# A change to a kernel

A Trainium2 kernel in Tile for eight cores. Each change is traced through the code before it is run; then its result is given, and at the end why.

## The inputs

From the reference program:

~~~python
kernel_name = 'mk_adj_preln_d2_adj_r2_bf4812'
~~~

The reference program's inputs, by name, type and shape, before any split over the cores:

~~~text
x: bfloat16 [8192, 128]
adj: bfloat16 [8192, 8192]
L0_gnn_h: bfloat16 [8192, 128]
L1_gnn_W_msg: bfloat16 [128, 128]
L1_gnn_b_msg: bfloat16 [128]
L1_gnn_W_ih: bfloat16 [384, 128]
L1_gnn_W_hh: bfloat16 [384, 128]
L1_gnn_b_ih: bfloat16 [384]
L1_gnn_b_hh: bfloat16 [384]
~~~

## The kernel

This version passes the check below.

~~~python
from concourse import mybir
from concourse.replica_groups import get_cc_xor_peer_info
BF = mybir.dt.bfloat16
F32 = mybir.dt.float32
ACT = mybir.ActivationFunctionType
ALU = mybir.AluOpType
ENG = mybir.EngineType
CORES = ("core_a", "core_b", "hbm")
def input_shard_spec():
    return {"adj": (CORES, None), "x": (CORES, None), "L0_gnn_h": (CORES, None)}
def kernel(tc, ins, outs):
    nc = tc.nc
    adj, x, h = ins["adj"], ins["x"], ins["L0_gnn_h"]
    out = outs[0]
    def rows(ap):
        return ap.rearrange("(p t) f -> p (t f)", t=8)
    adj_v = adj.rearrange("(m b e) (R q k) -> b R e q m k", m=128, b=4, e=2, R=8, q=4)
    out_v = out.rearrange("(R p t) f -> p R (t f)", R=8, p=128, t=8)
    with (
        tc.sbuf_pool(name="big", bufs=1) as big,
        tc.sbuf_pool(name="land", bufs=7) as land,
        tc.sbuf_pool(name="const", bufs=1) as cp,
        tc.sbuf_pool(name="work", bufs=2) as wp,
        tc.sbuf_pool(name="gates", bufs=2) as gp,
        tc.psum_pool(name="psl1", bufs=1) as psl1,
        tc.psum_pool(name="psl0", bufs=2) as psl0,
        tc.psum_pool(name="psg", bufs=1) as psg,
        tc.psum_pool(name="pst", bufs=2) as pst,
    ):
        T = [big.tile([128, 32, 256], F32, name=f"T{b}") for b in range(4)]
        H0 = [big.tile([128, 8, 256], BF, name=f"H0_{k}") for k in range(4)]
        M1 = [big.tile([128, 8, 128], BF, name=f"M1_{t}") for t in range(8)]
        PIECES = [(0, slice(0, 128)), (1, slice(0, 128)), (2, slice(0, 128)), (3, slice(0, 96))]
        PIECES += [(3, slice(96, 128))]
        Y = [H0[b] for b in range(4)]
        xo = cp.tile([128, 8, 128], BF, name="xo")
        x_rows = rows(x)
        for k in range(2):
            nc.sync.dma_start(
                out=xo[:, 4 * k : 4 * k + 4, :].rearrange("p t f -> p (t f)"), in_=x_rows[:, 512 * k : 512 * k + 512]
            )
        ho = cp.tile([128, 8, 128], BF, name="ho")
        h0 = cp.tile([128, 8, 128], BF, name="h0")
        eps = cp.tile([128, 1], F32, name="eps")
        warm = cp.tile([128, 1], F32, name="warm")
        def stats(src, n, tag):
            st = wp.tile([128, n, 6], F32, name=f"st{tag}")
            mv = wp.tile([128, n, 2], F32, name=f"mv{tag}")
            for t in range(n):
                nc.vector.bn_stats(out=st[:, t, :], in_=src[:, t, :])
            for t in range(n):
                nc.vector.bn_aggr(out=mv[:, t, :], in_=st[:, t, :])
            return mv
        with (
            tc.collective(
                replica_groups=[list(range(8))], shared_outs=[t[:] for t in H0 + M1], sems=17
            ) as cc,
            tc.manual_schedule(engines={ENG.PE, ENG.DVE, ENG.Activation, ENG.Pool, ENG.SP}),
        ):
            def gather(k, dst, src):
                n = cc.remote_dma_broadcast_einops(dst, src, remote_sem=cc.sems[k], repeat="R p c -> S p R c")
                cc.wait_inc(cc.sems[k], n, acquire=[dst])
            def to_rank0(k, dst, ps, src):
                for arm in tc.SwitchCoreId([ENG.Pool]):
                    me = arm.logical % 8
                    masks = [
                        get_cc_xor_peer_info(arm.logical - me + r, r, node_id_4=arm.node_id_4).peer_dma_mask
                        for r in range(8)
                    ]
                    peer = get_cc_xor_peer_info(arm.logical, me, node_id_4=arm.node_id_4)
                    cc.remote_dma(
                        dst[ps, me, :], src, remote_sem=cc.sems[k], pid=peer.peer_pid,
                        routing_id=peer.peer_routing_id, dma_engine_mask=peer.peer_dma_mask,
                    )
                    if me == 0:
                        cc.wait_inc(cc.sems[k], sum(bin(m).count("1") for m in masks), acquire=[dst[ps]])
            def load(k):
                t, R = divmod(k, 8)
                b, e = divmod(t, 2)
                A = land.tile([128, 4, 256], BF, name="A")
                nc.sync.dma_start(out=A[:], in_=adj_v[b, R, e])
                nc.vector.transpose(
                    out=T[b][:, 4 * R : 4 * R + 4, 128 * e : 128 * e + 128].rearrange("p c (r s) -> p s c r", s=4),
                    in_=A[:].rearrange("p s k -> p (s k)").bitcast(F32).rearrange("p (s r c) -> p s c r", s=4, c=4),
                )
            nc.vector.memset(eps[:], 1e-5)
            nc.vector.memset(warm[:], 1.0)
            nc.scalar.activation(warm[:], warm[:], ACT.Sqrt)
            def ln0_stats(k):
                mv = stats(xo[:, 2 * k : 2 * k + 2, :], 2, f"a{k}")
                sd = wp.tile([128, 2], F32, name=f"sd{k}")
                nc.scalar.activation(sd[:], mv[:, :, 1], ACT.Sqrt, bias=eps[:])
                return mv, sd
            def ln0_apply(k, mv, sd):
                rs = wp.tile([128, 2], F32, name=f"rs{k}")
                nc.vector.reciprocal(out=rs[:], in_=sd[:])
                hk = h0[:, 2 * k : 2 * k + 2, :]
                if k % 2 == 0:
                    for t in range(2):
                        nc.vector.tensor_scalar(
                            out=hk[:, t, :], in0=xo[:, 2 * k + t, :], scalar1=mv[:, t, 0:1], scalar2=rs[:, t : t + 1],
                            op0=ALU.subtract, op1=ALU.mult,
                        )
                    nc.vector.tensor_scalar_max(out=hk, in0=hk, scalar1=0.0)
                else:
                    nn = wp.tile([128, 2], F32, name=f"nn{k}")
                    nc.vector.scalar_tensor_tensor(
                        out=nn[:], in0=mv[:, :, 0], scalar=-1.0, in1=rs[:], op0=ALU.mult, op1=ALU.mult
                    )
                    for t in range(2):
                        nc.scalar.activation(
                            hk[:, t, :], xo[:, 2 * k + t, :], ACT.Relu, bias=nn[:, t : t + 1], scale=rs[:, t : t + 1]
                        )
                gather(k, H0[k][:], hk.rearrange("p t f -> p (t f)"))
            s0, s1 = ln0_stats(0), ln0_stats(1)
            ln0_apply(0, *s0)
            s2 = ln0_stats(2)
            ln0_apply(1, *s1)
            s3 = ln0_stats(3)
            ln0_apply(2, *s2)
            ln0_apply(3, *s3)
            nc.scalar.activation(warm[:], warm[:], ACT.Sigmoid)
            wn = cp.tile([128, 8, 128], BF, name="wn")
            wt = cp.tile([128, 8, 128], BF, name="wt")
            bias = cp.tile([128, 4], F32, name="bias")
            idf = cp.tile([128, 128], F32, name="idf")
            idb = cp.tile([128, 128], BF, name="idb")
            nc.gpsimd.memset(idf[:], 0.0)
            nc.gpsimd.affine_select(
                out=idf[:], in_=idf[:], compare_op=ALU.not_equal, fill=1.0, base=0,
                pattern=[[-1, 128]], channel_multiplier=1,
            )
            nc.gpsimd.memset(wn[:, 7, :], 0.0)
            def side_loads(k):
                if k == 5:
                    nc.sync.dma_start(out=wn[:, 0, :], in_=ins["L1_gnn_W_msg"][:, :])
                if k in (8, 32):
                    lo = 512 * (k // 32)
                    nc.sync.dma_start(
                        out=ho[:].rearrange("p t f -> p (t f)")[:, lo : lo + 512], in_=rows(h)[:, lo : lo + 512]
                    )
                if k == 64:
                    for c in range(4):
                        for t, nm in ((1, "L1_gnn_W_ih"), (4, "L1_gnn_W_hh")):
                            nc.sync.dma_start(
                                out=wn[32 * c : 32 * c + 32, t : t + 3, :].rearrange("r t (a s) -> r (t a) s", s=32),
                                in_=ins[nm][:, 32 * c : 32 * c + 32].rearrange("(a r) s -> r a s", r=32),
                            )
                    nc.sync.dma_start(out=wn[0:3, 7, :], in_=ins["L1_gnn_b_ih"].rearrange("(o p) -> o p", o=3))
                    nc.sync.dma_start(out=wn[3:6, 7, :], in_=ins["L1_gnn_b_hh"].rearrange("(o p) -> o p", o=3))
                    nc.sync.dma_start(out=wn[6:7, 7, :], in_=ins["L1_gnn_b_msg"].rearrange("(o p) -> o p", o=1))
            wmT = wt[:, 0, :]
            wihT = [wt[:, 1 + i, :] for i in range(3)]
            whhT = [wt[:, 4 + i, :] for i in range(3)]
            bcol = cp.tile([128, 7], F32, name="bcol")
            b_r, b_z = bias[:, 0:1], bias[:, 1:2]
            b_in, b_hn, b_msg = bcol[:, 2:3], bcol[:, 5:6], bcol[:, 6:7]
            def weight_transposes(ts):
                for t in ts:
                    tp = pst.tile([128, 512], F32, name="tp")
                    tpb = tp[:].bitcast(BF)[:, 0:128]
                    nc.tensor.transpose(tpb, wn[:, t, :], idb[:])
                    if t < 7:
                        nc.scalar.copy(out=wt[:, t, :], in_=tpb)
                    else:
                        nc.scalar.copy(out=bcol[:], in_=tpb[:, 0:7])
                if 7 in ts:
                    nc.gpsimd.tensor_add(out=bias[:, 0:2], in0=bcol[:, 0:2], in1=bcol[:, 3:5])
            base = cp.tile([128, 8, 128], F32, name="base")
            x1 = base
            h1 = cp.tile([128, 8, 128], BF, name="h1")
            h1T = cp.tile([128, 8, 128], BF, name="h1T")
            acc1t = [psl1.tile([128, 512], F32, name=f"acc1_{b}") for b in range(2)]
            acc1 = [acc1t[b % 2][:, (b // 2) * 256 : (b // 2) * 256 + 256] for b in range(4)]
            def adjT(b, R, c, e):
                return T[b][:, 4 * R + c, :].bitcast(BF).rearrange("p (i e)->p i e", e=2)[:, :, e]
            def l0_mm(t, R, acc, js):
                b, e = divmod(t, 2)
                for j in js:
                    nc.tensor.matmul(
                        acc[:, 0:128], lhsT=adjT(b, R, j // 2, j % 2)[:, e * 128 : e * 128 + 128],
                        rhs=H0[j // 2][:, R, (j % 2) * 128 : (j % 2) * 128 + 128],
                        start=(R == 0 and j == 0), stop=(R == 7 and j == 7), skip_group_check=True,
                    )
            mhalf = cp.tile([128, 1], F32, name="mhalf")
            nc.gpsimd.memset(mhalf[:], -0.5)
            def post(t, acc):
                xt = x1[:, t, :]
                nc.vector.scalar_tensor_tensor(
                    out=xt, in0=acc[:, 0:128], scalar=0.9, in1=xt, op0=ALU.mult, op1=ALU.add
                )
                mv = stats(x1[:, t : t + 1, :], 1, "b")
                ve = wp.tile([128, 1], F32, name="ve")
                nc.vector.tensor_scalar_add(out=ve[:], in0=mv[:, 0, 1:2], scalar1=1e-5)
                rp = wp.tile([128, 1], F32, name="rp")
                nc.gpsimd.tensor_tensor(out=rp[:], in0=ve[:], in1=mhalf[:], op=ALU.pow)
                nm = wp.tile([128, 1], F32, name="nm")
                nc.vector.tensor_scalar_mul(out=nm[:], in0=mv[:, 0, 0:1], scalar1=-1.0)
                nn = wp.tile([128, 1], F32, name="nn")
                nc.gpsimd.tensor_mul(out=nn[:], in0=nm[:], in1=rp[:])
                nc.scalar.activation(h1[:, t, :], xt, ACT.Relu, bias=nn[:], scale=rp[:])
            def m_tr(t):
                tp = pst.tile([128, 512], F32, name="tp")
                tpb = tp[:].bitcast(BF)[:, 0:128]
                nc.tensor.transpose(tpb, h1[:, t, :], idb[:])
                nc.scalar.copy(out=h1T[:, t, :], in_=tpb)
            def m_mm(t):
                mp = pst.tile([128, 512], F32, name="tp")
                nc.tensor.matmul(mp[:, 0:128], lhsT=h1T[:, t, :], rhs=wmT, start=True, stop=True)
                m = wp.tile([128, 128], BF, name="m")
                nc.scalar.copy(out=m[:], in_=mp[:, 0:128])
                gather(4 + t, M1[t][:], m[:])
            opened = set()
            def l1_mm(t, b, es, half, ps=slice(0, 128), last=False):
                c, e = divmod(t, 2)
                o = acc1_v[b][:, es, ps]
                for R in range(4 * half, 4 * half + 4):
                    nc.tensor.matmul(
                        o, lhsT=M1[t][:, R, :], rhs=adjT(b, R, c, e).rearrange("k (e p) -> k e p", e=2)[:, es, ps],
                        start=(b % 2 not in opened), stop=(last and R == 4 * half + 3), skip_group_check=True,
                    )
                    opened.add(b % 2)
            BOTH = slice(0, 2)
            acc1_v = [acc1[b].rearrange("f (e p) -> f e p" if b < 3 else "f (p e) -> f e p", e=2) for b in range(4)]
            class Piece:
                def __init__(self, i):
                    self.i = i
                    self.b, self.ps = PIECES[i]
                    self.n = self.ps.stop - self.ps.start
                    self.hT = h1T[:, 2 * self.b : 2 * self.b + 2, self.ps]
                    self.zh, self.p1 = zhp[i % 2]
                def gate(self, nm, dt=F32):
                    return gp.tile([128, 2, 128], dt, name=nm)[:, :, self.ps]
                def last(self, half):
                    l1_mm(7, self.b, BOTH, half, self.ps, half == 1)
                def relu(self):
                    self.msg = wp.tile([128, 2, self.n], BF, name=f"msg{self.n}")
                    nc.scalar.activation(self.msg[:], acc1_v[self.b][:, :, self.ps], ACT.Relu, bias=b_msg)
                def pre(self):
                    pool, names = (psg, ("ga", "gb")) if self.i % 2 == 0 else (psl0, ("acc0", "acc0"))
                    ga, gb = [pool.tile([128, 512], F32, name=nm) for nm in names]
                    n = self.n
                    self.g = g = [
                        gt[:, o : o + 2 * n].rearrange("f (e p) -> f e p", e=2)
                        for gt, o in ((ga, 0), (ga, 2 * n), (gb, 0), (gb, 2 * n))
                    ]
                    for k, first in ((0, True), (1, False), (3, True)):
                        nc.tensor.matmul(
                            g[k], lhsT=whhT[min(k, 2)], rhs=self.hT, start=first, stop=False, skip_group_check=True
                        )
                def gates(self):
                    for k in (0, 2, 1):
                        nc.tensor.matmul(
                            self.g[k], lhsT=wihT[k], rhs=self.msg[:], start=False, stop=True, skip_group_check=True
                        )
                def sig_r(self):
                    self.r = self.gate("gr")
                    nc.scalar.activation(self.r, self.g[0], ACT.Sigmoid, bias=b_r)
                def sig_z(self):
                    self.z = self.gate("gz", BF)
                    nc.scalar.activation(self.z, self.g[1], ACT.Sigmoid, bias=b_z)
                def rh(self):
                    self.n2 = self.gate("gn2")
                    nc.vector.scalar_tensor_tensor(
                        out=self.n2, in0=self.g[3], scalar=b_hn, in1=self.r, op0=ALU.add, op1=ALU.mult
                    )
                def add(self):
                    nc.vector.tensor_add(out=self.n2, in0=self.n2, in1=self.g[2])
                def tanh(self):
                    self.nn = self.gate("gnn", BF)
                    nc.scalar.activation(self.nn, self.n2, ACT.Tanh, bias=b_in)
                def zc(self):
                    self.c = self.gate("gzc", BF)
                    nc.vector.tensor_scalar(
                        out=self.c, in0=self.z, scalar1=-1.0, scalar2=1.0, op0=ALU.mult, op1=ALU.add
                    )
                def zhm(self):
                    nc.vector.tensor_mul(out=self.zh[:, :, self.ps], in0=self.z, in1=self.hT)
                def prod(self):
                    nc.vector.tensor_mul(out=self.p1[:, :, self.ps], in0=self.nn, in1=self.c)
                def out_zh(self):
                    self.tp = pst.tile([128, 512], F32, name="tp")
                    self.back(self.zh, True)
                def out_p(self):
                    self.back(self.p1, False)
                def back(self, src, first):
                    for e in range(2):
                        nc.tensor.matmul(
                            self.tp[:, e * 128 : e * 128 + 128], lhsT=src[:, e, :], rhs=idb[:],
                            start=(first and e == 0), stop=not first, skip_group_check=True,
                        )
                def send(self):
                    b, ps = self.b, self.ps
                    yb = wp.tile([128, 2, 128], BF, name="yb")
                    nc.vector.tensor_add(
                        out=yb[ps], in0=self.tp[ps, 0:256].rearrange("p (t f) -> p t f", t=2),
                        in1=x1[ps, 2 * b : 2 * b + 2, :],
                    )
                    to_rank0(12 + self.i, Y[b], ps, yb[ps].rearrange("p t f -> p (t f)"))
                    nc.sync.dma_start(out=out_v[ps, :, 256 * b : 256 * b + 256], in_=Y[b][ps])
            zhp = [[cp.tile([128, 2, 128], BF, name=f"{nm}{k}") for nm in ("zh", "p1")] for k in range(2)]
            for pair in zhp:
                for z in pair:
                    nc.gpsimd.memset(z[:], 0.0)
            ahead = list(range(64))
            def load_to(k):
                while ahead and ahead[0] <= k:
                    side_loads(ahead[0])
                    load(ahead.pop(0))
                    if not ahead:
                        side_loads(64)
            LEAD = [1, 2, 2, 3, 3, 3, 3, 3]
            UNIT = 0.53
            units = [(t, i, half) for i in range(8) for t in range(7) for half in range(2)]
            now, ready = 12.0, {}
            def arrive(k):
                late = 0.4 * (k >= 8) + 0.4 * (k >= 32) + 0.73 * max(0, k // 8 - 1)
                return 25.1 + 0.794 * (k - 7) + late
            def fill_unit():
                for u in units:
                    t, i, half = u
                    if ready.get(t, 1e9) <= now and arrive(8 * i + 4 * half + 3) <= now:
                        units.remove(u)
                        l1_mm(t, i // 2, slice(i % 2, i % 2 + 1), half)
                        return True
                return False
            load_to(2)
            nc.vector.tensor_copy(out=idb[:], in_=idf[:])
            load_to(4)
            accs, pending = {}, []
            def run_pending():
                nonlocal now
                for p in list(pending):
                    if p[0] <= now:
                        pending.remove(p)
                        p[1](*p[2:])
                        now += 0.07
            HEAD = 6
            for t in range(8):
                acc = psl0.tile([128, 512], F32, name="acc0")
                if t == 0:
                    load_to(HEAD)
                    for q in range(4):
                        for R in range(HEAD):
                            l0_mm(0, R, acc, (2 * q, 2 * q + 1))
                            now += 0.14
                    weight_transposes([0])
                    now = max(now, arrive(HEAD))
                for R in range(8):
                    if t == 0 and R < HEAD:
                        continue
                    k = 8 * t + R
                    load_to(k + LEAD[t])
                    while now < arrive(k):
                        run_pending()
                        if fill_unit():
                            now += UNIT / 2
                        else:
                            now += 0.1
                    run_pending()
                    l0_mm(t, R, acc, range(8))
                    now += UNIT
                    if R == 5 + 2 * (t == 0):
                        nc.vector.scalar_tensor_tensor(
                            out=base[:, t, :], in0=ho[:, t, :], scalar=0.1, in1=xo[:, t, :], op0=ALU.mult, op1=ALU.add
                        )
                post(t, acc)
                start = max(now + 0.15, arrive(min(63, 8 * t + 7 + LEAD[t])) - 0.17)
                pending.append((start + 2.4, m_tr, t))
                pending.append((start + 3.0, m_mm, t))
                ready[t] = start + (8.2 if t < 7 else 7.0)
            weigh = [now + 6.0]
            while now < ready[7]:
                run_pending()
                if weigh and weigh[0] <= now:
                    for t in (1, 4):
                        nc.vector.transpose(
                            out=wt[:, t : t + 3, :].rearrange("p t f -> p (t f)"),
                            in_=wn[:, t : t + 3, :].rearrange("p t f -> p (t f)"),
                        )
                    weight_transposes([7])
                    weigh.pop(0)
                    now += 0.07
                if fill_unit():
                    now += UNIT / 2
                else:
                    now += 0.1
            print("left", len(units), now, ready)
            for p in pending:
                p[1](*p[2:])
            blocks = [[] for _ in PIECES]
            for t in range(7):
                for half in range(2):
                    for b in range(4):
                        left = [e for e in range(2) if (t, 2 * b + e, half) in units]
                        if b < 3 or len(left) == 1:
                            for e in left:
                                blocks[b].append(((t, b, slice(e, e + 1), half), 0.27))
                        elif left:
                            for i in range(3, len(PIECES)):
                                n = PIECES[i][1].stop - PIECES[i][1].start
                                blocks[i].append(((t, b, BOTH, half, PIECES[i][1]), UNIT * n / 128))
            LAT = {"PE": 0.22, "ACT": 0.2, "DVE": 0.15}
            ops = []
            def op(eng, dur, fn, *deps):
                ops.append((eng, dur, fn, deps))
                return len(ops) - 1
            done = {}
            for i in range(len(PIECES)):
                P = Piece(i)
                n = P.n
                fill = [op("PE", dt, (lambda args=args: l1_mm(*args))) for args, dt in blocks[i]]
                h0_ = op("PE", UNIT * n / 128, lambda P=P: P.last(0), *fill)
                h1_ = op("PE", UNIT * n / 128, lambda P=P: P.last(1), h0_)
                free = [done[i - 2, "prod"], done[i - 2, "send"]] if i > 1 else []
                pre = op("PE", 0.4 * n / 128, P.pre, *free, *([h1_] if i == 3 else [done[3, "last"]] if i == 4 else []))
                done[i, "last"] = h1_
                relu = op("ACT", 0.15 + 0.21 * n / 128, P.relu, h1_, *free)
                gates = op("PE", 0.4 * n / 128, P.gates, relu, pre)
                r = op("ACT", 0.15 + 0.21 * n / 128, P.sig_r, gates)
                rh = op("DVE", 0.13 + 0.27 * n / 128, P.rh, r)
                z = op("ACT", 0.15 + 0.21 * n / 128, P.sig_z, gates, r)
                add = op("DVE", 0.07 + 0.27 * n / 128, P.add, rh)
                tanh = op("ACT", 0.19 + 0.21 * n / 128, P.tanh, add)
                zc = op("DVE", 0.07 + 0.13 * n / 128, P.zc, z)
                zhm = op("DVE", 0.07 + 0.13 * n / 128, P.zhm, z)
                done[i, "prod"] = op("DVE", 0.07 + 0.13 * n / 128, P.prod, tanh, zc)
                ozh = op("PE", 0.14, P.out_zh, zhm, *free)
                o = op("PE", 0.14, P.out_p, done[i, "prod"], ozh)
                done[i, "send"] = op("DVE", 0.34, P.send, o)
            finish, clock = {}, {"PE": 0.0, "ACT": 0.0, "DVE": 0.0}
            left = list(range(len(ops)))
            rank = {k: (ops[k][2].__name__ == "<lambda>" and not ops[k][3], k) for k in left}
            while left:
                best = None
                for k in left:
                    eng, dur, fn, deps = ops[k]
                    if any(d not in finish for d in deps):
                        continue
                    est = max([clock[eng]] + [finish[d] + (LAT[ops[d][0]] if ops[d][0] != eng else 0.06 * (eng != "PE")) for d in deps])
                    if best is None or (est, rank[k]) < best[0]:
                        best = ((est, rank[k]), k)
                (est, _), k = best
                eng, dur, fn, deps = ops[k]
                fn()
                clock[eng] = finish[k] = est + dur
                left.remove(k)
~~~

## The check

Each version is built for the chip and then run in the instruction-level simulator with its race detector on. The run must end, and the outputs must be finite and agree with the reference within bounds. A version can fail by a data race, a semaphore race, a deadlock, NaN or inf, wrong values, a read of memory that it has not written, or a refusal by the build. The simulator fills memory that was never written with NaN and refuses most reads of bytes that still belong to an earlier tile. Tile gives a tile its slot at its first write; tiles of one tag take their slots in the order in which the code first writes them, while other ready work may be reordered; a deadlock over slots is found when the kernel is built.

## Change 1, to the kernel above

~~~diff
--- before.py
+++ after.py
@@ -131,13 +131,14 @@
                 pattern=[[-1, 128]], channel_multiplier=1,
             )
             nc.gpsimd.memset(wn[:, 7, :], 0.0)
+            HO = {8: (0, 256), 14: (256, 512), 32: (512, 1024)}
             def side_loads(k):
                 if k == 5:
                     nc.sync.dma_start(out=wn[:, 0, :], in_=ins["L1_gnn_W_msg"][:, :])
-                if k in (8, 32):
-                    lo = 512 * (k // 32)
+                if k in HO:
+                    lo, hi = HO[k]
                     nc.sync.dma_start(
-                        out=ho[:].rearrange("p t f -> p (t f)")[:, lo : lo + 512], in_=rows(h)[:, lo : lo + 512]
+                        out=ho[:].rearrange("p t f -> p (t f)")[:, lo:hi], in_=rows(h)[:, lo:hi]
                     )
                 if k == 64:
                     for c in range(4):
@@ -182,22 +183,21 @@
                         rhs=H0[j // 2][:, R, (j % 2) * 128 : (j % 2) * 128 + 128],
                         start=(R == 0 and j == 0), stop=(R == 7 and j == 7), skip_group_check=True,
                     )
-            mhalf = cp.tile([128, 1], F32, name="mhalf")
-            nc.gpsimd.memset(mhalf[:], -0.5)
-            def post(t, acc):
+            def post(t, acc, between):
                 xt = x1[:, t, :]
                 nc.vector.scalar_tensor_tensor(
                     out=xt, in0=acc[:, 0:128], scalar=0.9, in1=xt, op0=ALU.mult, op1=ALU.add
                 )
+                between()
                 mv = stats(x1[:, t : t + 1, :], 1, "b")
-                ve = wp.tile([128, 1], F32, name="ve")
-                nc.vector.tensor_scalar_add(out=ve[:], in0=mv[:, 0, 1:2], scalar1=1e-5)
                 rp = wp.tile([128, 1], F32, name="rp")
-                nc.gpsimd.tensor_tensor(out=rp[:], in0=ve[:], in1=mhalf[:], op=ALU.pow)
-                nm = wp.tile([128, 1], F32, name="nm")
-                nc.vector.tensor_scalar_mul(out=nm[:], in0=mv[:, 0, 0:1], scalar1=-1.0)
+                nc.gpsimd.tensor_scalar(
+                    out=rp[:], in0=mv[:, 0, 1:2], scalar1=1e-5, scalar2=-0.5, op0=ALU.add, op1=ALU.pow
+                )
                 nn = wp.tile([128, 1], F32, name="nn")
-                nc.gpsimd.tensor_mul(out=nn[:], in0=nm[:], in1=rp[:])
+                nc.gpsimd.scalar_tensor_tensor(
+                    out=nn[:], in0=mv[:, 0, 0:1], scalar=-1.0, in1=rp[:], op0=ALU.mult, op1=ALU.mult
+                )
                 nc.scalar.activation(h1[:, t, :], xt, ACT.Relu, bias=nn[:], scale=rp[:])
             def m_tr(t):
                 tp = pst.tile([128, 512], F32, name="tp")
@@ -361,10 +361,10 @@
                     l0_mm(t, R, acc, range(8))
                     now += UNIT
                     if R == 5 + 2 * (t == 0):
-                        nc.vector.scalar_tensor_tensor(
+                        nc.gpsimd.scalar_tensor_tensor(
                             out=base[:, t, :], in0=ho[:, t, :], scalar=0.1, in1=xo[:, t, :], op0=ALU.mult, op1=ALU.add
                         )
-                post(t, acc)
+                post(t, acc, lambda: load_to(8 * t + 8 + LEAD[t]))
                 start = max(now + 0.15, arrive(min(63, 8 * t + 7 + LEAD[t])) - 0.17)
                 pending.append((start + 2.4, m_tr, t))
                 pending.append((start + 3.0, m_mm, t))
~~~

### Trace

**Step 1. The hunks in order.**
- Hunk 1: `HO` splits the `ho` loads. They now start at k = 8, 14 and 32, with columns 0:256, 256:512 and 512:1024 of SBUF tile `ho` and of `rows(h)`, on the SP queue.
- Hunk 2: `mhalf` and its memset go. `post` takes `between` and calls it after the first DVE operation. Tags `ve` and `nm` of pool `wp` go. `rp` comes from a Pool `tensor_scalar` and `nn` from a Pool `scalar_tensor_tensor`, both reading `mv`.
- Hunk 3: the `base[:, t, :]` operation moves from DVE to Pool. `post` receives a lambda that calls `load_to(8 * t + 8 + LEAD[t])`.
- No PSUM tile, no collective semaphore and no `cc.sems` index changes.

**Step 2. Is every column of `ho` written before its read?**
`rows` gives "(p t) f -> p (t f)" with t=8, so a row is 8 × 128 = 1024 columns. The three ranges tile 0..1024 without gap or overlap, and t owns columns 128t to 128t+127.
- t = 0: the read is emitted at R = 7, k = 7. `load_to(7 + 1)` has already popped 8, and `side_loads(8)` emits 0:256. Covered.
- t = 1: the read is at R = 5, k = 13, columns 128:256, from the same DMA.
- t = 2: k = 21, columns 256:384. `load_to(k + LEAD[t])` passed 14 long before; t = 1, R = 4 already gives `load_to(14)`.
- t = 4: k = 37, columns 512:640; 32 was popped during t = 3 (k = 29 gives 32).
- t = 7: k = 61, columns 896:1024, same DMA.

`ahead` walks every integer from 0 to 63, so no key of `HO` is skipped. Each DMA side has matching shape [128, hi-lo]. The DMA-to-Pool order is a dependency on tile `ho`, which Tile tracks.

**Step 3. Does `between` emit loads in a wrong order or skip any?**
`load_to` pops from the front of `ahead`, so the sequence stays 0, 1, 2, …; only its place in the DVE stream moves.
- t = 0: after R = 7 loads through 8 are out. `between` asks for 8 + 1 = 9, so load 9 alone is added. Next, t = 1, R = 0 asks for 8 + 2 = 10.
- t = 3: after R = 7 loads reach 31 + 3 = 34; `between` asks for 24 + 8 + 3 = 35.
- t = 7: R = 7 has asked for 66, `ahead` is empty, and the call does nothing. `side_loads(64)` ran once, with load 63, at k = 60.

The lambda is called inside `post`, before t changes, so late binding does not matter.

**Step 4. Can the earlier load block the queues?**
Load 9 takes a slot of `land`, seven in all; it needs the one of load 2, whose transpose is earlier on DVE. Load 35 needs the slot of load 28, likewise earlier. On DVE the order in `post` is now: accumulate into `xt`, transpose of load 8t+8+LEAD[t], `bn_stats`. That transpose waits for its DMA on SP, and that DMA for a slot released by an earlier transpose. No wait points forward. The destination `T[b][:, 4R:4R+4, 128e:...]` is a distinct strip for each k, so the transpose overwrites nothing that an earlier matmul still reads.

**Step 5. Does moving `base` to Pool make a cycle through the gathers?**
Pool now holds `base(t)` among gathers and `rp`/`nn`. The placement of `wait_inc` in `gather` is not shown, so the harsher case is taken: it blocks Pool until all eight cores have sent.

For t = 2, DVE's `post(2)` waits for `base(2)`. Pool may have `gather(4 + 0)` ahead of it. That gather needs `m` of t = 0, made by `m_mm(0)` from `h1[:, 0, :]`, which needs `post(0)`, emitted before. `post(0)` needs `base(0)`, emitted earlier still, with the H0 gathers before it. Those depend on `h0` alone.

For t = 7 the chain is the same: any gather ahead of `base(7)` is for t ≤ 6 and its producers are all emitted earlier. Every core emits the same order here, as only `to_rank0` switches by core. Each wait therefore points to something earlier in one common order, so the cycle is absent even under the harsher reading. The `pending` gather of t − 1 may come after `base(t)`; it does not feed `base(t)`.

**Step 6. Cross-engine hazards on `base`/`x1`, `mv`, `rp`, `nn`.**
`x1 = base` is one tile. Pool writes slice t, and DVE then reads and rewrites it in `post`. Formerly both were on DVE. Tile tracks write-then-read through the access history and emits the semaphore. ACT reads the slice afterwards, and `send` reads it near the end.

`mv` of tag `mvb` has two slots. Pool now reads it in both new operations, so the `bn_aggr` of t + 2 waits for Pool's `nn(t)`, emitted two rounds before. `rp` is written by Pool and read by the next Pool operation. The Trainium skill, on the GPSIMD engine, warns that successive Pool instructions do not order the eight cores when another core's partitions are read. Here both are [128, 1] over the same partitions, so each core reads its own write, and the tracked dependency also covers it.

**Step 7. Are the values the same?**
`tensor_scalar` applies op0 with scalar1, then op1 with scalar2: (var + 1e-5) ^ −0.5. That equals the old `ve ** mhalf`. `mv[:, 0, 1:2]` is variance and `0:1` mean, as in the removed lines. `scalar_tensor_tensor` gives (mean × −1.0) × rp, the old `nm * rp`. `ln0_apply` uses the same form for its `nn`, on DVE. `base` keeps scalar 0.1 and both operands. No leftover reader of `mhalf`, `ve` or `nm` is printed.

**Step 8. Are the operands legal for Pool?**
`ho` and `xo` are bf16 SBUF tiles, `base` is an F32 SBUF tile, and `mv`, `rp`, `nn` are F32 in SBUF. The PSUM operand `acc` stays on `nc.vector`, so the ban on GpSimd touching PSUM is not met. Scalars are immediates, and every operand starts at partition 0. `ALU.pow` is already used on Pool in the passing `tensor_tensor`. Whether the builder accepts `scalar_tensor_tensor` on Pool, and `tensor_scalar` with pow there, the Trainium skill does not say. This remains the one open point, since no printed line shows that form on Pool.

**Step 9. Remaining places.**
`wp` and `cp` only lose tags, so space shrinks. `nn1`/`nn3` of `ln0_apply` carry other names than `nn`. The simulated time `now` is not altered by `between`, so the PE order and the `units` list stay unchanged. PSUM groups and `opened` are untouched.

**Step 10. Weighing.**
No fault is found on order, values, memory or slots. The riskiest new access is Pool's write of `base[:, t, :]` before DVE's `in1=xt`; the tracked dependency on the single tile `base` closes it, and Step 5 shows its wait points backward. The residual risk is a build refusal of the Pool forms in Step 8. The forecast is a pass.

Verdict before the run: it passes the check (chance of passing: 80 in 100).

### Result

The version was refused by the build.

~~~text
ValueError: I-337: Engine Pool is invalid for TensorScalarPtr instruction. Must be DVE. A scalar_tensor_tensor runs only on the Vector engine (DVE), and the compiler refuses the program. Use nc.vector.scalar_tensor_tensor
~~~

## Trying a fix

The message says that `scalar_tensor_tensor` is a TensorScalarPtr instruction which Pool may not run; only DVE may. The change writes this form on Pool twice: for `base[:, t, :]`, and for `nn` in `post`. The `base` line is emitted first, at t = 0, R = 7, before `post(0, ...)`, so it is likely the one refused, with `nn` next. Step 8 left this form open without settling it. A repair has to supply both values on Pool from forms that it accepts. Each is split in two: a multiply by an immediate, then a two-tensor operation. `tensor_mul` and `tensor_add` already run on Pool in the passing kernel. Moving the lines back to DVE would also build, but would undo what the change set out to do.

~~~diff
--- before.py
+++ after.py
@@ -196,7 +196,7 @@
                 )
                 nn = wp.tile([128, 1], F32, name="nn")
-                nc.gpsimd.scalar_tensor_tensor(
-                    out=nn[:], in0=mv[:, 0, 0:1], scalar=-1.0, in1=rp[:], op0=ALU.mult, op1=ALU.mult
-                )
+                nm = wp.tile([128, 1], F32, name="nm")
+                nc.gpsimd.tensor_scalar_mul(out=nm[:], in0=mv[:, 0, 0:1], scalar1=-1.0)
+                nc.gpsimd.tensor_mul(out=nn[:], in0=nm[:], in1=rp[:])
                 nc.scalar.activation(h1[:, t, :], xt, ACT.Relu, bias=nn[:], scale=rp[:])
             def m_tr(t):
@@ -362,7 +362,6 @@
                     now += UNIT
                     if R == 5 + 2 * (t == 0):
-                        nc.gpsimd.scalar_tensor_tensor(
-                            out=base[:, t, :], in0=ho[:, t, :], scalar=0.1, in1=xo[:, t, :], op0=ALU.mult, op1=ALU.add
-                        )
+                        nc.gpsimd.tensor_scalar_mul(out=base[:, t, :], in0=ho[:, t, :], scalar1=0.1)
+                        nc.gpsimd.tensor_add(out=base[:, t, :], in0=base[:, t, :], in1=xo[:, t, :])
                 post(t, acc, lambda: load_to(8 * t + 8 + LEAD[t]))
                 start = max(now + 0.15, arrive(min(63, 8 * t + 7 + LEAD[t])) - 0.17)
~~~

No `scalar_tensor_tensor` is left on Pool. The intermediate product stays F32 in `base` or `nm`, so the values hold, and every wait still points backward. Tag `nm` returns with its former size, so space does not exceed the passing kernel's. The new risk is the build's view of a Pool `tensor_scalar` with immediates, above all the one with pow for `rp`, which the first refusal may have hidden. That form takes no second tensor, so a pass is likelier. Chance of passing: 85 in 100.

The patched version was refused by the build.

~~~text
AssertionError: tensor_scalar on nc.gpsimd: op0=add and op1=pow must each be one of bypass, add, subtract, mult, max, min, is_equal, is_gt, is_ge, is_le, is_lt, the Pool engine's TENSOR_SCALAR op set (neuron-cc: NCC_IXCG966 "Instruction engine check failed (Pool)"; a bit-vector op pair is a Vector-engine-only form there, NCC_IBIR766). not_equal and the bit-vector ops run on nc.vector.tensor_scalar; divide, pow, mod and abs_max on neither engine's tensor_scalar
~~~

### A second try, on top of the first

The first fault is gone: the build now gets past `base` and stops at another line of the change, which the first refusal hid. The message says that a `tensor_scalar` on `nc.gpsimd` takes only listed operations; op0=add is among them and op1=pow is not, and the Vector engine's `tensor_scalar` has no pow either. The only such line is `rp` in `post`, with `scalar1=1e-5, scalar2=-0.5`. The change set it off by folding the addition and the power into one instruction and dropping `mhalf`. The repair here supplies the power as a Pool `tensor_tensor`, the form that passed in the original kernel, so `mhalf` and `ve` return. The addition stays on Pool, as the change intended. The two `tensor_scalar_mul` lines use mult, which is listed.

~~~diff
--- before.py
+++ after.py
@@ -184,4 +184,6 @@
                         start=(R == 0 and j == 0), stop=(R == 7 and j == 7), skip_group_check=True,
                     )
+            mhalf = cp.tile([128, 1], F32, name="mhalf")
+            nc.gpsimd.memset(mhalf[:], -0.5)
             def post(t, acc, between):
                 xt = x1[:, t, :]
@@ -192,7 +194,7 @@
                 mv = stats(x1[:, t : t + 1, :], 1, "b")
                 rp = wp.tile([128, 1], F32, name="rp")
-                nc.gpsimd.tensor_scalar(
-                    out=rp[:], in0=mv[:, 0, 1:2], scalar1=1e-5, scalar2=-0.5, op0=ALU.add, op1=ALU.pow
-                )
+                ve = wp.tile([128, 1], F32, name="ve")
+                nc.gpsimd.tensor_scalar_add(out=ve[:], in0=mv[:, 0, 1:2], scalar1=1e-5)
+                nc.gpsimd.tensor_tensor(out=rp[:], in0=ve[:], in1=mhalf[:], op=ALU.pow)
                 nn = wp.tile([128, 1], F32, name="nn")
                 nm = wp.tile([128, 1], F32, name="nm")
~~~

Every Pool `tensor_scalar` form now uses only add or mult, and pow stands in the `tensor_tensor` that passed before. Tags `mhalf` and `ve` bring the space back to that of the passing kernel. The Pool chain in `post` has four operations on the same partitions, all fed by earlier work, so no wait points forward. What remains is a fault later in the run that both refusals hid, such as the earlier load in `between`; Steps 3 and 4 hold there. Chance of passing: 91 in 100.

The patched version passed the check.

The run confirms that all the printed forms on Pool are now accepted and that order and values hold; it was not made on a chip. The patch cures both faults for the check and gives up only the fused forms and the removal of `mhalf`, `ve` and `nm`. "Moving the lines back to DVE would also build" is false: `rp` with pow would still be refused.

## Why change 1 failed

The rule comes from the build: `scalar_tensor_tensor` is a Vector-engine instruction, whatever its operands. A second rule shows in the first try's run: Pool's `tensor_scalar` takes a fixed set of operations, without pow. Before the change neither was met: `base` and the negated mean were on `nc.vector`, `nn` was a Pool `tensor_mul`, and pow stood in a Pool `tensor_tensor`. No ordering is involved.

On a chip. The build refuses this version, so no program exists and nothing reaches a chip.

The trace in hindsight. The fault lies in Step 8. It asked the right question, "Whether the builder accepts `scalar_tensor_tensor` on Pool", left it open, and the forecast stood at a pass. The printed code gave a warning: every `scalar_tensor_tensor` of the passing kernel, in `ln0_apply`, `post`, `rh` and the `base` line, is on `nc.vector`, while Pool's arithmetic is `tensor_tensor`, `tensor_mul` and `tensor_add`. That pattern does not prove the rule, but two added instructions of a form never used on that engine deserved far more doubt than the 20 in 100 that the forecast left.

Step 8 also leaned on `ALU.pow` being used on Pool in `tensor_tensor`. That does not carry over to `tensor_scalar`, as the first try's run showed. The patched version keeps pow in the old form.

Step 5 is wrong that the placement of `wait_inc` in `gather` is not shown: `gather` is printed, and calls `cc.wait_inc(cc.sems[k], n, acquire=[dst])` right after the broadcast. By default that wait executes nothing and holds no engine; this core's later accesses to the buffers in `acquire=` wait. The conclusion that `base` on Pool makes no cycle survives. The slot and column counts of Steps 2 to 4 hold.

To carry over. When a change moves or fuses an operation, check that the engine has that instruction and, within it, that operation, apart from the operands: by this build's messages, `scalar_tensor_tensor` is accepted on DVE only, and Pool's `tensor_scalar` does not take the pow that its `tensor_tensor` takes.
